# A change to a kernel

A Trainium2 kernel in raw Bass. Each change is traced through the code before it is run; then its result is given, and at the end why.

## The inputs

From the reference program:

~~~python
kernel_name = 'mk_xattn_ffn_d1_seqx_r4_5dd2bf'
~~~

The reference program's inputs, by name, type and shape:

~~~text
x: float32 [4, 1024, 256]
ctx_1024: float32 [4, 154, 256]
L0_xattn_Wq: float32 [256, 256]
L0_xattn_bq: float32 [256]
L0_xattn_Wk: float32 [256, 256]
L0_xattn_bk: float32 [256]
L0_xattn_Wv: float32 [256, 256]
L0_xattn_bv: float32 [256]
L0_xattn_Wo: float32 [256, 256]
L0_xattn_bo: float32 [256]
L0_ffn_router_w: float32 [256, 8]
L0_ffn_router_b: float32 [8]
L0_ffn_expert_up: float32 [8, 1024, 256]
L0_ffn_expert_down: float32 [8, 256, 1024]
~~~

## The kernel

This version passes the check below. Parts that the changes do not touch are left out, as marked.

~~~python
from contextlib import ExitStack
import concourse.bass as bass
from concourse import mybir
P = 128
B, S, D = 4, 1024, 256
SK = 154
H, HD = 16, 16
E, F = 8, 1024
DC = D // P
TOKENS = B * S
TILES = TOKENS // P
PAIRS = TILES // 2
BATCH_TILES = S // P
# ... lines 14 to 16 left out
COLS = H * SK
CHUNKS = -(-COLS // P)
PADDED = CHUNKS * P
GROUPS = [(c, o, n) for c in range(DC) for o, n in ((0, 3), (3, 3), (6, 2))]
SLOTS = 3
TURNS = CHUNKS // 4
VH = HD + 1
VCOLS = 3 * 2 * VH
KREST = SK - P
DOWN_AT = DC * F
EW = DOWN_AT + F // P * D
# ... lines 28 to 39 stand in the diff
F16 = mybir.dt.float16
BF16 = mybir.dt.bfloat16
I32 = mybir.dt.int32
ALU = mybir.AluOpType
ACT = mybir.ActivationFunctionType
# ... lines 45 to 51 stand in the diff
    for p in range(PAIRS + 2):
        late, mid, more = 0 <= p - 2 < PAIRS, 0 <= p - 1 < PAIRS, p + 1 < PAIRS
        for what, there in (("n2", late), ("at0", mid), ("x", more), ("at1", mid)):
# ... lines 55 to 71 left out
        return PJ_USE[p, what]
    return p * 5 + b + (PJ_USE[FIRST_BODY, what] - 5 * FIRST_BODY if what != "count" else PJ_USE[FIRST_BODY + 3, what] - 5 * (FIRST_BODY + 3))
def tile_there(t):
# ... lines 75 to 81 stand in the diff
        def sem(name):
            return ctx.enter_context(nc.semaphore(name))
        n2_dram = nc.dram_tensor("n2_dram", [TOKENS, D], F32, kind="Internal").ap()
# ... lines 85 to 87 left out
        W = sb("W", [P, E * EW])
        Vall = W[:, EARLY * EW:EARLY * EW + B * CHUNKS * VCOLS // 2].bitcast(BF16)
        KB = W[:, (EARLY + 1) * EW:(EARLY + 1) * EW + B * COLS]
        rest = W[:, (EARLY + 1) * EW + B * COLS:E * EW]
        wk_sb = rest[:, 0:512].rearrange("p (c n) -> p c n", c=DC)
        wv_sb = rest[:, 512:1024].rearrange("p (c n) -> p c n", c=DC)
        qT = rest[:, 1024:1536].rearrange("p (c t k) -> p c t k", c=DC, t=2)
        q_odd = rest[:, 1536:1792].rearrange("p (c k) -> p c k", c=DC)
        cst = sb("cst", [P, C_ALL])
        ident = cst[:, C_ID:C_ID + P]
        tri = sb("tri", [P, P], BF16)
        ones = sb("ones", [P, P], BF16)
        sel = sb("sel", [P, 4, SELW], BF16)
        wq_sb = sb("wq_sb", [P, DC, D])
        wo_sb = sb("wo_sb", [P, DC, D])
        wr_sb = sb("wr_sb", [P, DC, E])
        bq_sb = sb("bq_sb", [P, DC])
        bk_sb = sb("bk_sb", [P, DC])
# ... lines 106 to 114 stand in the diff
        xt = sb("xt", [P, 2, D])
        xn = sb("xn", [P, 2, D])
        xnT = sb("xnT", [P, 2, DC, P])
# ... lines 118 to 121 left out
        mx = sb("mx", [P, H])
        SX = sb("SX", [P, 2, PADDED])
        hi = sb("hi", [P, PADDED], F16)
# ... lines 125 to 132 stand in the diff
        atT = sb("atT", [P, DC, P])
        xr = sb("xr", [P, 2, D])
        x2 = sb("x2", [P, 2, D])
# ... lines 136 to 138 left out
        n2 = sb("n2", [P, 2, D])
# ... lines 140 to 142 left out
        T8 = BATCH_TILES
        rt = sb("rt", [P, 8, T8, E])
        rs = sb("rs", [P, 8, T8])
        Mb = sb("Mb", [P, T8, E], BF16)
        cnt = sb("cnt", [P, E])
# ... lines 148 to 158 stand in the diff
        xgT = lo[:, 4 * D:8 * D].bitcast(F32).rearrange("p (s c k) -> p s c k", s=2, c=DC)
        hh = SX[:, :, 0:F]
        hT = SX[:, :, F:2 * F]
        y = lo[:, 0:4 * D].bitcast(F32).rearrange("p (s d) -> p s d", s=2)
        banks = ctx.enter_context(nc.psum_tensor("banks", [P, 8, 512], F32))
        SC = [banks[:, s, :] for s in range(SLOTS)]
        PT = [banks[:, 3 + s, :] for s in range(2)]
        O = banks[:, 5, :]
        TR = banks[:, 6, :]
        PJ = banks[:, 7, :]
        UP = [[banks[:, 2 * s + u, :] for u in range(2)] for s in range(2)]
        HTp = [banks[:, 4 + s, :] for s in range(2)]
        XTp = banks[:, 6, :]
        Y = banks[:, 7, :]
        cst_in_s = sem("constants_loaded")
        ctx_in = sem("context_and_wk_loaded")
        wv_in = sem("wv_loaded")
        wts_in = sem("attention_weights_loaded")
# ... lines 177 to 186 stand in the diff
        list_set = sem("list_filler_made")
        x_loaded = sem("x_loaded")
        ln1_step = sem("ln1_step")
# ... lines 190 to 209 left out
        idg_ready = sem("rows_to_gather")
        ids_ready = sem("rows_to_add")
        gathered = [sem(f"gathered{s}") for s in range(GROUP)]
# ... lines 213 to 216 left out
        added = sem("rows_added")
        META_STEPS = 11
        block = ctx.enter_context(nc.Block())
# ... lines 220 to 225 stand in the diff
            nc.sync.sem_inc(n2_stored, 32)
            sp.dma_start(ctx_sb, ctxT.rearrange("(c p) b k -> p c b k", p=P)).then_inc(ctx_in, 16)
# ... lines 228 to 236 stand in the diff
                if not isinstance(p, int) or p > 0:
# ... lines 238 to 243 stand in the diff
            sp.dma_start(bq_sb[:], bq).then_inc(wts_in, 16)
            sp.dma_start(br_sb[:], br).then_inc(wts_in, 16)
            sp.dma_start(bo_bc[:], bo.unsqueeze(0).broadcast_to([P, D])).then_inc(wts_in, 16)
            def load_xr(m, par):
                if not tile_there(m):
                    return
                if not isinstance(m, int) or m > 1:
                    sp.wait_ge(ln2_step, 2 * m - 3)
                sp.dma_start(xr[:, par, :], x_tiles[bass.ds(m, 1)].rearrange("o p d -> p (o d)")).then_inc(xr_loaded[par], 16)
            def store(m, par):
                if not tile_there(m):
                    return
                sp.wait_ge(n2_done, m + 1)
                sp.wait_ge(x2_stored, 16 * m + 32)
                sp.wait_ge(n2_stored, 16 * m + 32)
                sp.dma_start(out_rows[bass.ds(m * P, P)], x2[:, par, :]).then_inc(x2_stored, 16)
                sp.dma_start(n2_dram[bass.ds(m * P, P)], n2[:, par, :]).then_inc(n2_stored, 16)
# ... lines 261 to 271 left out
            sp.wait_ge(s_full, 6 * 2 * BATCH_TILES)
# ... lines 273 to 277 left out
            sp.wait_ge(meta_step, META_STEPS)
            sp.wait_ge(scattered, 16 * 2 * TILES + 16)
            def load_rows(g):
                if not isinstance(g, int) or g > 0:
                    sp.wait_ge(idg_ready, GROUP * (g - 1) + 1)
                for j in range(GROUP):
                    t = g * GROUP + j
# ... lines 285 to 295 stand in the diff
            nc.gpsimd.memset(eps[:], EPS).then_inc(init_done, 1)
            nc.gpsimd.memset(gate[:], 0.0).then_inc(init_done, 1)
            nc.gpsimd.sem_inc(gate_step, 1)
            nc.gpsimd.memset(filler[:, :, 0], NOBODY).then_inc(list_set, 1)
            nc.gpsimd.memset(filler[:, :, 1], 0.0).then_inc(list_set, 1)
# ... lines 301 to 312 stand in the diff
            def rstd1(p):
                pool.wait_ge(ln1_step, LN1_STEPS * p + 2)
                nc.gpsimd.tensor_tensor(rs1[:], mv1[:, :, 1], eps[:], ALU.add).then_inc(ln1_rstd, 1)
                pool.wait_ge(ln1_rstd, 2 * p + 1)
                nc.gpsimd.tensor_tensor(rs1[:], rs1[:], half_pow[:], ALU.pow).then_inc(ln1_rstd, 1)
            def residual(m, par, nth):
                pool.wait_ge(xr_loaded[par], 16 * (nth + 1))
                nc.gpsimd.tensor_tensor(xr[:, par, :], xr[:, par, :], bo_bc[:], ALU.add).then_inc(xr_ready, 1)
            def rstd2(m):
                pool.wait_ge(ln2_step, 2 * m + 2)
                nc.gpsimd.tensor_tensor(rs2[:, 0:1], mv2[:, 1:2], eps[:, 0:1], ALU.add).then_inc(ln2_rstd, 1)
                pool.wait_ge(ln2_rstd, 2 * m + 1)
                nc.gpsimd.tensor_tensor(rs2[:, 1:2], rs2[:, 0:1], half_pow[:, 0:1], ALU.pow).then_inc(ln2_rstd, 1)
            def scatter(b, part):
                pool.wait_ge(rt_step, ROUTE_STEPS * (b + 1) + 1)
                gate_op(b * 4 + part)
                for t in range(part * T8 // 4, (part + 1) * T8 // 4):
                    for k in range(2):
                        pool.indirect_dma_start(
# ... lines 332 to 337 stand in the diff
                    if par == 0 and pair_there(p + 1):
                        rstd1(p + 1)
                    if tile_there(m):
# ... lines 341 to 363 left out
            def gather(t, j, count):
                pool.wait_ge(idg_ready, t + 1)
                if not isinstance(t, int) or t >= GROUP:
                    pool.wait_ge(xt_full, t - GROUP + 1)
                gate_op(count)
                pool.indirect_dma_start(
                    out=xg[:, j, :], out_offset=None, in_=n2_dram,
                    in_offset=bass.IndirectOffsetOnAxis(ap=idg[:, j, :], axis=0)).then_inc(gathered[j], 16)
            def add_rows(t, j, count):
                pool.wait_ge(y_done, t + 1)
                pool.wait_ge(ids_ready, t + 1)
                if not isinstance(t, int) or t > 0:
                    pool.wait_ge(added, 16 * t)
                gate_op(count)
                pool.indirect_dma_start(
                    out=out_rows, out_offset=bass.IndirectOffsetOnAxis(ap=ids[:, j % 2, :], axis=0),
                    in_=y[:, j % 2, :], in_offset=None, bounds_check=TOKENS - 1, oob_is_err=False,
                    compute_op=ALU.add).then_inc(added, 16)
            for t in range(AHEAD):
                gather(t, t, 4 * B + t)
            def group(g):
                for j in range(GROUP):
                    t = g * GROUP + j
# ... lines 387 to 398 stand in the diff
            pe.wait_ge(ctx_in, 48)
            for f in range(DC):
                for h in range(2):
                    for c in range(DC):
                        last = mm(banks[:, 2 * f + h, 0:2 * SK], wk_sb[:, c, f * P:(f + 1) * P],
                                  ctx_sb[:, c, 2 * h:2 * h + 2, :], start=c == 0, stop=c == DC - 1)
# ... lines 405 to 433 stand in the diff
                for t in range(2):
                    for c in range(DC):
                        last = nc.tensor.transpose(TR[:, (2 * t + c) * P:(2 * t + c + 1) * P],
                                                   xn[:, t, c * P:(c + 1) * P], ident)
                last.then_inc(tr_full, 1)
            def project_q(tr, use):
                pe.wait_ge(tr_empty, tr + 1)
                pe.wait_ge(pj_empty, use)
                for f in range(DC):
                    for c in range(DC):
                        last = mm(PJ[:, f * 2 * P:(f + 1) * 2 * P], wq_sb[:, c, f * P:(f + 1) * P],
                                  xnT[:, :, c, :], start=c == 0, stop=c == DC - 1, skip_group_check=True)
                last.then_inc(pj_full, 1)
# ... lines 447 to 455 left out
            def turn_probs(k, par, j):
                if not tile_there(k):
                    return
                heads = min(-(-(j + 1) * 4 * P // SK), H)
# ... lines 460 to 463 left out
                for c in range(4):
                    last = nc.tensor.transpose(PT[(par + j) % 2][:, c * P:(c + 1) * P],
                                               SX[:, par, (4 * j + c) * P:(4 * j + c + 1) * P], ident)
                last.then_inc(pt_full, 1)
            def weigh(k, par, pair, j):
# ... lines 469 to 474 left out
                for c in range(4 * j, 4 * j + 4):
                    h0 = P * c // SK
                    w = VH if h0 == H - 1 else 2 * VH
                    for n, (probs, part) in enumerate(((hi, 0), (hi, 1), (hi, 2), (lo, 0), (lo, 1))):
                        at = c * VCOLS + part * 2 * VH
                        last = mm(O[:, h0 * VH:h0 * VH + w], probs[:, c * P:(c + 1) * P],
# ... lines 481 to 483 left out
            def turn_attn(m, use):
                pe.wait_ge(attn_done, m + 1)
                pe.wait_ge(tr_empty, use)
                for c in range(DC):
                    last = nc.tensor.transpose(TR[:, c * P:(c + 1) * P], attn[:, c * P:(c + 1) * P], ident)
# ... lines 489 to 495 left out
            def turn_n2(p, use):
                pe.wait_ge(n2_done, 2 * p + 2)
                pe.wait_ge(tr_empty, use)
                for par in range(2):
                    for c in range(DC):
                        last = nc.tensor.transpose(TR[:, (2 * par + c) * P:(2 * par + c + 1) * P], n2[:, par, c * P:(c + 1) * P], ident)
                last.then_inc(tr_full, 1)
            def logits(tr, use):
                pe.wait_ge(tr_empty, tr + 1)
                pe.wait_ge(pj_empty, use)
                for c in range(DC):
                    last = mm(PJ[0:E, 0:2 * P], wr_sb[:, c, :], n2T[:, c, :], start=c == 0, stop=c == DC - 1)
                last.then_inc(pj_full, 1)
            def turn_logits():
                for t in range(2):
                    last = nc.tensor.transpose(PJ[:, t * E:(t + 1) * E], lgT[:, t * P:(t + 1) * P], ident[0:E, 0:E])
                last.then_inc(pj_full, 1)
            def count_experts(b, use):
# ... lines 514 to 516 left out
                for t in range(T8):
                    last = mm(PJ[:, (t + 1) * E:(T8 + 1) * E].rearrange("p (t e) -> p t e", e=E), ones[:],
# ... lines 519 to 521 left out
            def tick(p, par, b, routes=False):
# ... lines 523 to 525 left out
                late, mid, more = pair_there(p - 2), tile_there(m), pair_there(p + 1)
# ... lines 527 to 552 left out
            def body(p, b, routes=False):
                if pair_there(p):
                    pe.wait_ge(pj_empty, pj_use(p, b, "first") if isinstance(p, int) else pj_use(p, b, "first") - 1)
                tick(p, 0, b)
                if pair_there(p):
# ... lines 558 to 570 stand in the diff
            with pe.Fori(0, B - 1) as b:
                with pe.Fori(0, BATCH_PAIRS - 1) as j:
                    body(b * BATCH_PAIRS + j + FIRST_BODY, b)
                body(b * BATCH_PAIRS + (FIRST_BODY + BATCH_PAIRS - 1), b, routes=True)
            for p in range(LAST_BODY + 1, PAIRS + 2):
                body(p, B - 1, routes=p == PAIRS + 1)
            pe.wait_ge(pj_empty, pj_use(PAIRS + 1, B - 1, "count") + 1)
            pe.wait_ge(meta_step, META_STEPS)
            pe.wait_ge(experts_in, 32 * E)
            def turn_tokens(t, j, g):
# ... lines 581 to 583 left out
                for c in range(DC):
                    last = nc.tensor.transpose(XTp[:, c * P:(c + 1) * P], xg[:, j, c * P:(c + 1) * P], ident)
                last.then_inc(xt_full, 1)
            def up(t, par):
# ... lines 588 to 591 left out
                for u in range(2):
                    for c in range(DC):
                        last = mm(UP[par][u], xgT[:, par, c, :], W[:, bass.ds(v + (c * F + u * 512), 512)],
                                  start=c == 0, stop=c == DC - 1)
                    last.then_inc(up_full, 1)
                return v
            def turn_hidden(t, par):
                for u in range(2):
# ... lines 600 to 602 left out
                    for c in range(4):
                        k = 4 * u + c
                        last = nc.tensor.transpose(HTp[u][:, c * P:(c + 1) * P], hh[:, par, k * P:(k + 1) * P], ident)
                    last.then_inc(ht_full, 1)
            def down(t, par):
                v = pe.value_load(exw[0:1, bass.ds(t, 1)], min_val=0, max_val=(E - 1) * EW)
                for k in range(F // P):
# ... lines 610 to 615 left out
                    last = mm(Y[:, 0:D], hT[:, par, k * P:(k + 1) * P], W[:, bass.ds(v + (DOWN_AT + k * D), D)],
                              start=k == 0, stop=k == F // P - 1)
                last.then_inc(y_full, 1)
            def step(t, j, g, turn=True, more=True):
                turn_hidden(t, j % 2)
                if more:
                    up(t + 1, (j + 1) % 2)
                if turn:
                    turn_tokens(t + 2, (j + 2) % GROUP, g + (j + 2) // GROUP)
                down(t, j % 2)
            turn_tokens(0, 0, 0)
            up(0, 0)
# ... lines 628 to 655 stand in the diff
                    act.wait_ge(pj_full, before)
                A(xnT[:], TR[:].rearrange("p (t c k) -> p t c k", t=2, c=DC), ACT.Copy).then_inc(tr_empty, 1)
            def take_q(p, pj):
                act.wait_ge(pj_full, pj + 1)
                for f in range(DC):
                    A(qT[:, f, 0, :], PJ[:, f * 2 * P:f * 2 * P + P], ACT.Identity, bias=bq_sb[:, f:f + 1])
                    last = A(q_odd[:, f, :], PJ[:, f * 2 * P + P:(f + 1) * 2 * P], ACT.Identity, bias=bq_sb[:, f:f + 1])
                last.then_inc(pj_empty, 1)
            def take_q_odd(p, made):
# ... lines 665 to 667 left out
                A(qT[:, :, 1, :], q_odd, ACT.Copy).then_inc(q_ready, 1)
            def expo(n, par, g):
# ... lines 670 to 673 left out
                for h in range(w):
                    head = c * (H // DC) + o + h
                    last = A(SX[:, par, head * SK:(head + 1) * SK], SC[g % SLOTS][:, h * SK:(h + 1) * SK], ACT.Exp,
                             bias=mx[:, head:head + 1], scale=-1.0)
                last.then_inc(exp_done, 1)
            def take_hi(k, par, j):
# ... lines 680 to 684 left out
                A(hi[:, j * 4 * P:(j + 1) * 4 * P], PT[(par + j) % 2], ACT.Copy).then_inc(hi_done, 1)
            def take_atT(tr, before):
                act.wait_ge(tr_full, tr + 1)
                act.wait_ge(pj_full, before)
                A(atT[:], TR[:, 0:D].rearrange("p (c k) -> p c k", c=DC), ACT.Copy).then_inc(tr_empty, 1)
# ... lines 690 to 693 left out
            def take_lgT(pj):
                act.wait_ge(pj_full, pj + 1)
                A(lgT[:], PJ[0:E, 0:2 * P], ACT.Identity, bias=br_sb[:, 0:1]).then_inc(pj_empty, 1)
            def take_lg(pj, b, j):
                act.wait_ge(pj_full, pj + 1)
                act.wait_ge(rt_step, ROUTE_STEPS * b + 1)
                A(Lg[:, bass.ds(j * 2 * E, 2 * E)], PJ[:, 0:2 * E], ACT.Copy).then_inc(pj_empty, 1)
            def router_exp(b):
                act.wait_ge(rt_step, ROUTE_STEPS * b + 3)
                A(rt[:, 1], rt[:, 0], ACT.Exp).then_inc(rt_exp, 1)
            def tick(p, par, b, j, routes=False):
                n = p * 2 + par
                k, m = n - 1, n - 2
                late, mid, more = pair_there(p - 2), tile_there(m), pair_there(p + 1)
# ... lines 708 to 710 left out
                for g in range(6):
# ... lines 712 to 725 left out
                        take_lg(pj_use(p, b, "lgt"), b, j)
                    if g == 5 and par == 0 and more:
                        take_xnT(tr_use(p, "x"), before)
# ... lines 729 to 736 stand in the diff
                with act.Fori(0, BATCH_PAIRS - 1) as j:
                    body(b * BATCH_PAIRS + j + FIRST_BODY, b, j)
                body(b * BATCH_PAIRS + (FIRST_BODY + BATCH_PAIRS - 1), b, BATCH_PAIRS - 1, routes=True)
# ... lines 740 to 748 left out
            def take_xgT(t, par):
# ... lines 750 to 752 left out
                A(xgT[:, par], XTp[:, 0:D].rearrange("p (c k) -> p c k", c=DC), ACT.Copy).then_inc(xt_empty, 1)
            def gelu(t, par):
                for u in range(2):
                    act.wait_ge(up_full, 2 * t + u + 1)
                    if u == 0 and (not isinstance(t, int) or t > 1):
                        act.wait_ge(ht_full, 2 * (t - 1))
                    A(hh[:, par, u * 512:(u + 1) * 512], UP[par][u], ACT.Gelu).then_inc(gelu_done, 1)
            def take_hT(t, par):
                act.wait_ge(ht_full, 2 * t + 2)
                if not isinstance(t, int) or t > 1:
                    act.wait_ge(y_full, t - 1)
                A(hT[:, par, 4 * P:8 * P], HTp[1], ACT.Copy).then_inc(ht_act, 1)
            act.wait_ge(pv_done, TURNS * TILES)
            take_xgT(0, 0)
            gelu(0, 0)
            take_xgT(1, 1)
            def step(t, par):
                take_hT(t, par)
                gelu(t + 1, 1 - par)
# ... lines 772 to 827 stand in the diff
                V.bn_stats(st1[:, 1, :], xt[:, 1, :]).then_inc(ln1_step, 1)
            def ln1_aggr(p):
                V.bn_aggr(mv1[:, 0, :], st1[:, 0, :])
                V.bn_aggr(mv1[:, 1, :], st1[:, 1, :]).then_inc(ln1_step, 1)
            def ln1_apply(p, turned):
# ... lines 833 to 835 left out
                for t in range(2):
                    last = V.tensor_scalar(xn[:, t, :], xt[:, t, :], mv1[:, t, 0:1], rs1[:, t:t + 1], ALU.subtract, ALU.mult)
                last.then_inc(ln1_step, 1)
            def take_max(n, g):
# ... lines 840 to 844 left out
                V.tensor_reduce(mx[:, h:h + w], SC[g % SLOTS][:, 0:w * SK].rearrange("p (h k) -> p h k", k=SK), AX.X, ALU.min).then_inc(s_max, 1)
            def take_lo(k, par, j):
# ... lines 847 to 851 left out
                at = slice(j * 4 * P, (j + 1) * 4 * P)
                V.tensor_tensor(lo[:, at], PT[(par + j) % 2], hi[:, at], ALU.subtract).then_inc(pt_empty, 1)
            def normalise(k, turned):
                Ov = O[:, 0:H * VH].rearrange("p (h v) -> p h v", v=VH)
                dve.wait_ge(pv_done, TURNS * (k + 1))
                V.reciprocal(rden[:], Ov[:, :, HD]).then_inc(rden_done, 1)
# ... lines 858 to 860 left out
                V.tensor_tensor(attn[:].rearrange("p (h d) -> p h d", h=H), Ov[:, :, 0:HD],
                                rden[:].unsqueeze(2).broadcast_to([P, H, HD]), ALU.mult).then_inc(attn_done, 1)
# ... lines 863 to 878 left out
            def tick(p, par, b, routes=False):
                n = p * 2 + par
                k, m = n - 1, n - 2
                more, mid = par == 0 and pair_there(p + 1), tile_there(m)
# ... lines 883 to 914 left out
            def route(b, part, lg, count):
                steps = ROUTE_AT[part]
                def link(ins):
                    nonlocal steps
                    steps += 1
                    ins.then_inc(rt_step, 1)
                    dve.wait_ge(rt_step, ROUTE_STEPS * b + steps + 1)
# ... lines 922 to 949 left out
                if part == 4:
                    dve.wait_ge(pj_full, count + 1)
                    link(V.tensor_tensor(row, PJ[:, 0:T8 * E].rearrange("p (t e) -> p t e", e=E), over_t(cnt[:]), ALU.add))
                    V.tensor_tensor(cnt[:], cnt[:], PJ[:, T8 * E:(T8 + 1) * E], ALU.add).then_inc(pj_empty, 1)
                    link(V.tensor_tensor(row, row, over_t(cst[:, C_BASE:C_BASE + E]), ALU.add))
                    dve.wait_ge(scattered, 16 * 2 * T8 * b + 16)
# ... lines 956 to 959 left out
                    for k, w in enumerate((w1, w2)):
                        V.tensor_copy(ent[:, :, k, 0], tok[:])
                        V.tensor_copy(ent[:, :, k, 1], w)
                    link(V.tensor_scalar(tok[:], tok[:], float(S), None, ALU.add))
                assert steps == (ROUTE_AT + (ROUTE_STEPS,))[part + 1], steps
# ... lines 965 to 974 stand in the diff
                with dve.Fori(0, BATCH_PAIRS - 1) as j:
                    body(b * BATCH_PAIRS + j + FIRST_BODY, b)
                body(b * BATCH_PAIRS + (FIRST_BODY + BATCH_PAIRS - 1), b, routes=True)
            for p in range(LAST_BODY + 1, PAIRS + 2):
                body(p, B - 1, routes=p == PAIRS + 1)
            steps = 0
            def link(ins):
                nonlocal steps
                steps += 1
# ... lines 984 to 1004 stand in the diff
            link(V.tensor_scalar(within, within, float(P), None, ALU.mult))
            link(V.scalar_tensor_tensor(off[:], expert, float(LIST), within, ALU.mult, ALU.add))
            assert steps == META_STEPS
            def rows_to_gather(t, j, g):
                dve.wait_ge(lst_loaded, 16 * GROUP * (g + 1))
                if not isinstance(g, int) or g > 0:
                    dve.wait_ge(gathered[j], 16 * g)
                V.tensor_scalar(idg[:, j, :], lst[:, bass.ds(t, 1), 0], float(TOKENS - 1), None, ALU.min).then_inc(idg_ready, 1)
            def rows_to_add(t, par):
                if not isinstance(t, int) or t > 1:
                    dve.wait_ge(added, 16 * (t - 1))
                V.tensor_scalar(ids[:, par, :], lst[:, bass.ds(t, 1), 0], 0.0, None, ALU.max).then_inc(ids_ready, 1)
            def take_hT(t, par):
                dve.wait_ge(ht_full, 2 * t + 1)
                if not isinstance(t, int) or t > 1:
                    dve.wait_ge(y_full, t - 1)
                V.tensor_copy(hT[:, par, 0:4 * P], HTp[0]).then_inc(ht_dve, 1)
            def take_y(t, par):
                dve.wait_ge(y_full, t + 1)
                if not isinstance(t, int) or t > 1:
                    dve.wait_ge(added, 16 * (t - 1))
# ... lines 1026 to 1043 stand in the diff
    from concourse.bass_utils import run_bass_kernel_spmd
    g = {k: np.asarray(v) for k, v in inputs.items()}
    cst = np.zeros((P, C_ALL), np.float32)
    p = np.arange(P)
    cst[:, C_ID:C_ID + P] = np.eye(P)
    cst[:, C_TRI:C_TRI + P] = p[:, None] < p[None, :]
    cst[:, C_HM:C_HM + H // DC] = (p[:, None] // HD == np.arange(H // DC)[None, :]) * -HD ** -0.5
# ... lines 1051 to 1064 stand in the diff
        return np.ascontiguousarray(v.reshape(DC, P).T)
    arrays = {
        "x": np.ascontiguousarray(g["x"]),
        "ctxT": np.ascontiguousarray(g["ctx_1024"].transpose(2, 0, 1)),
        "wqT": T(g["L0_xattn_Wq"]), "bq": cols(g["L0_xattn_bq"]),
        "wkT": T(g["L0_xattn_Wk"]), "bk": cols(g["L0_xattn_bk"]),
# ... lines 1071 to 1082 left out
~~~

## The check

Each version is built for the chip and then run in the instruction-level simulator with its race detector on. The run must end, and the outputs must be finite and agree with the reference within bounds. A version can fail by a data race, a semaphore race, a deadlock, NaN or inf, wrong values, a read of memory that it has not written, or a refusal by the build. The simulator fills memory that was never written with NaN and refuses most reads of bytes that still belong to an earlier tile. The race detector takes semaphore waits and drains, with what follows from them, as order. Queue order serves between TensorE's matmuls and transposes, except in the row-tile case below; on another engine it does not order a compute instruction's write after an earlier compute instruction's read, whatever the distance. It also counts as data races, when nothing orders them, two engines on one PSUM bank and 32-partition quadrant, reads included; two matmuls from different row tiles of one tiling mode into one bank and quadrant; and two Pool instructions in which different Q7 cores both read or both write the same 16 partitions, the cores being counted from each operand's start partition. A wait on an engine's compute instruction covers its earlier compute instructions. Most reads of SBUF or PSUM bytes last written under another tensor's name are refused, padding included.

## Change 1, to the kernel above

~~~diff
--- before.py
+++ after.py
@@ -28,12 +28,14 @@
 LIST = TOKENS
 BLOCKS = 2 * TOKENS // P + E - 1
 GROUP = 4
-STEPS = -(-BLOCKS // GROUP) * GROUP
+FULL = (BLOCKS - 3) // GROUP
+TABLE = -(-BLOCKS // GROUP) * GROUP
 AHEAD = 3
+assert FULL * GROUP + AHEAD == BLOCKS
 LIST_ROWS = E * LIST + 8 * P
 NOBODY = 2.0 * TOKENS
 EARLY = 4
-C_ID, C_TRI, C_HM, C_DESC, C_BASE, C_TOK, C_J, C_M = 0, 128, 256, 264, 272, 280, 288, 288 + STEPS
+C_ID, C_TRI, C_HM, C_DESC, C_BASE, C_TOK, C_J, C_M = 0, 128, 256, 264, 272, 280, 288, 288 + TABLE
 C_ALL = C_M + 32
 SELW = 282
 F32 = mybir.dt.float32
@@ -45,7 +47,6 @@
 AX = mybir.AxisListType
 LN1_STEPS = 3
 ROUTE_STEPS = 24
-V_STEPS = 10
 ROUTE_AT = (0, 2, 5, 11, 17)
 def bank_uses():
     turned, projected = {(-1, "x"): 0}, {(-1, "q"): 0}
@@ -75,7 +76,7 @@
     return not isinstance(t, int) or 0 <= t < TILES
 def pair_there(p):
     return not isinstance(p, int) or 0 <= p < PAIRS
-def bass_xattn_moe(nc, x, ctxT, wqT, bq, wkT, bk, wvT, bv, woT, bo, wr, br, upT, dnT, cst_in, sel_in, out):
+def bass_xattn_moe(nc, x, ctxT, wqT, bq, wkT, bk, wvT, bv, woT, bo, wr, br, upT, dnT, cst_in, sel_in_dram, out):
     with ExitStack() as ctx:
         def sb(name, shape, dt=F32):
             return ctx.enter_context(nc.sbuf_tensor(name, shape, dt))
@@ -106,9 +107,8 @@
         br_sb = sb("br_sb", [E, 1])
         bo_bc = sb("bo_bc", [P, D])
         bv_bc = sb("bv_bc", [P, D])
-        v_f = sb("v_f", [P, D])
-        v_r = sb("v_r", [P, D])
-        vp = [sb("vp0", [P, 3, H, VH], BF16), sb("vp1", [KREST, 3, H, VH], BF16)]
+        vp = sb("vp", [P, 2, B, 3, H, VH], BF16)
+        bkm = sb("bkm", [P, H // DC])
         half_pow = sb("half_pow", [P, 2])
         eps = sb("eps", [P, 2])
         gate = sb("gate", [P, 2])
@@ -125,8 +125,9 @@
         lo = sb("lo", [P, PADDED], F16)
         early = SX[:].rearrange("p s n -> p (s n)")
         ctx_sb = early[:, 0:DC * B * SK].rearrange("p (c b k) -> p c b k", c=DC, b=B)
-        kT = early[:, 1232:1232 + DC * B * SK].rearrange("p (c b k) -> p c b k", c=DC, b=B)
-        sel_f = early[:, 2464:2464 + 4 * SELW].rearrange("p (a x) -> p a x", a=4)
+        sel_f = early[:, 1232:1232 + 4 * SELW].rearrange("p (a x) -> p a x", a=4)
+        v_f = hi[:, 0:8 * D].bitcast(F32).rearrange("p (s x) -> p s x", s=2)
+        v_r = lo[:, 0:8 * D].bitcast(F32).rearrange("p (s x) -> p s x", s=2)
         filler = early[:, 3600:3600 + 2 * LIST_ROWS // P].rearrange("p (n a) -> p n a", a=2)
         rden = sb("rden", [P, H])
         attn = sb("attn", [P, D])
@@ -148,11 +149,11 @@
         tok = sb("tok", [P, T8])
         ent = sb("ent", [P, T8, 2, 2])
         pos = sb("pos", [P, 2, T8], I32)
-        meta = sb("meta", [1, 4, STEPS])
+        meta = sb("meta", [1, 4, TABLE])
         blk = sb("blk", [1, 4, E])
-        exw = sb("exw", [1, STEPS], I32)
-        off = sb("off", [1, STEPS], I32)
-        lst = sb("lst", [P, STEPS, 2])
+        exw = sb("exw", [1, TABLE], I32)
+        off = sb("off", [1, TABLE], I32)
+        lst = sb("lst", [P, TABLE, 2])
         idg = sb("idg", [P, GROUP, 1], I32)
         ids = sb("ids", [P, 2, 1], I32)
         xg = hi[:, 0:GROUP * 2 * D].bitcast(F32).rearrange("p (s d) -> p s d", s=GROUP)
@@ -177,10 +178,12 @@
         experts_in = sem("experts_loaded")
         init_done = sem("constants_made")
         k_ps = sem("k_in_psum")
-        kT_done = sem("kT_done")
-        KB_done = sem("KB_done")
+        bias_done = sem("key_biases_masked")
+        KB_act, KB_dve = sem("keys_by_act"), sem("keys_by_dve")
         v_ps = sem("v_in_psum")
-        v_step = sem("value_parts_step")
+        v_add, v_sub, v_last = sem("values_whole"), sem("values_less_first_part"), sem("third_parts")
+        v_p0, v_p1 = sem("first_parts"), sem("second_parts")
+        sel_in, sel_made = sem("row_picks_loaded"), sem("row_picks_made")
         vsel_ps = sem("chunk_values_in_psum")
         vst_a = sem("chunk_values_by_act")
         vst_d = sem("chunk_values_by_dve")
@@ -220,6 +223,14 @@
         def load_expert(engine, e):
             engine.dma_start(W[:, e * EW:e * EW + DOWN_AT].rearrange("p (c f) -> p c f", c=DC), upT[e].rearrange("(c p) f -> p c f", p=P)).then_inc(experts_in, 16)
             engine.dma_start(W[:, e * EW + DOWN_AT:(e + 1) * EW].rearrange("p (k d) -> p k d", d=D), dnT[e].rearrange("(k p) d -> p k d", p=P)).then_inc(experts_in, 16)
+        KBv = KB.rearrange("p (b c h k) -> p b c h k", b=B, c=DC, k=SK)
+        Vallv = Vall.rearrange("p (b x) -> p b x", b=B)
+        def keys_in_psum(f):
+            return banks[:, 2 * f:2 * f + 2, 0:2 * SK].rearrange("p h (b k) -> p h b k", b=2)
+        def part(b, a):
+            return vp[:, :, b, a, :, 0:HD]
+        def heads(v):
+            return v.rearrange("p (w h d) -> p w h d", w=2, h=H)
         @block.sync
         def _(sp):
             nc.sync.sem_inc(x2_stored, 32)
@@ -228,9 +239,6 @@
             sp.dma_start(wk_sb, wkT.rearrange("(c p) n -> p c n", p=P)).then_inc(ctx_in, 16)
             sp.dma_start(bk_sb[:], bk).then_inc(ctx_in, 16)
             sp.dma_start(cst[:], cst_in).then_inc(cst_in_s, 16)
-            sp.dma_start(sel_f, sel_in).then_inc(cst_in_s, 16)
-            sp.dma_start(wv_sb, wvT.rearrange("(c p) n -> p c n", p=P)).then_inc(wv_in, 16)
-            sp.dma_start(bv_bc[:], bv.unsqueeze(0).broadcast_to([P, D])).then_inc(wv_in, 16)
             def load_x(p):
                 if not pair_there(p):
                     return
@@ -238,6 +246,9 @@
                     sp.wait_ge(ln1_step, LN1_STEPS * p)
                 sp.dma_start(xt[:], x_tiles[bass.ds(p * 2, 2)].rearrange("t p d -> p t d")).then_inc(x_loaded, 16)
             load_x(0)
+            sp.dma_start(wv_sb, wvT.rearrange("(c p) n -> p c n", p=P)).then_inc(wv_in, 16)
+            sp.dma_start(bv_bc[:], bv.unsqueeze(0).broadcast_to([P, D])).then_inc(wv_in, 16)
+            sp.dma_start(sel_f, sel_in_dram).then_inc(sel_in, 16)
             sp.dma_start(wq_sb[:], wqT.rearrange("(c p) n -> p c n", p=P)).then_inc(wts_in, 16)
             sp.dma_start(wo_sb[:], woT.rearrange("(c p) n -> p c n", p=P)).then_inc(wts_in, 16)
             sp.dma_start(wr_sb[:], wr.rearrange("(c p) n -> p c n", p=P)).then_inc(wts_in, 16)
@@ -285,11 +296,11 @@
                     v = sp.value_load(off[0:1, bass.ds(t, 1)], min_val=0, max_val=LIST_ROWS - P)
                     sp.dma_start(lst[:, bass.ds(t, 1), :].rearrange("p o a -> p (o a)"), list_dram[bass.ds(v, P)]).then_inc(lst_loaded, 16)
             load_rows(0)
-            with sp.Fori(1, STEPS // GROUP) as g:
+            with sp.Fori(1, TABLE // GROUP) as g:
                 load_rows(g)
             sp.wait_ge(x2_stored, 16 * (TILES + 2))
             sp.wait_ge(n2_stored, 16 * (TILES + 2))
-            sp.wait_ge(added, 16 * STEPS)
+            sp.wait_ge(added, 16 * BLOCKS)
         @block.gpsimd
         def _(pool):
             nc.gpsimd.memset(half_pow[:], -0.5).then_inc(init_done, 1)
@@ -301,12 +312,7 @@
             pool.wait_ge(list_set, 2)
             pool.dma_start(list_dram.rearrange("(p n) a -> p n a", p=P), filler).then_inc(scattered, 16)
             pool.wait_ge(scattered, 16)
-            pool.wait_ge(KB_done, 16)
-            pool.wait_ge(v_ps, 2 * B)
-            nc.gpsimd.memset(SX[:, 1, COLS:PADDED], 0.0).then_inc(init_done, 1)
-            nc.gpsimd.memset(SX[:, 0, COLS:PADDED], 0.0).then_inc(init_done, 1)
-            pool.wait_ge(init_done, 5)
-            pool.wait_ge(wts_in, 96)
+            pool.wait_ge(init_done, 3)
             def gate_op(nth):
                 pool.wait_ge(gate_step, nth + 1)
                 nc.gpsimd.tensor_tensor(gate[:, 1:2], gate[:, 0:1], gate[:, 0:1], ALU.add).then_inc(gate_step, 1)
@@ -332,6 +338,12 @@
                             out=list_dram, out_offset=bass.IndirectOffsetOnAxis(ap=pos[:, k, t:t + 1], axis=0),
                             in_=ent[:, t, k, :], in_offset=None).then_inc(scattered, 16)
             rstd1(0)
+            pool.wait_ge(sel_made, 1)
+            pool.wait_ge(v_ps, 2 * B)
+            nc.gpsimd.memset(SX[:, 1, COLS:PADDED], 0.0).then_inc(init_done, 1)
+            nc.gpsimd.memset(SX[:, 0, COLS:PADDED], 0.0).then_inc(init_done, 1)
+            pool.wait_ge(init_done, 5)
+            pool.wait_ge(wts_in, 96)
             def body(p, routed=None, parts=()):
                 for par in range(2):
                     m = p * 2 - 2 + par
@@ -387,12 +399,10 @@
                     gather(t + AHEAD, (j + AHEAD) % GROUP, 4 * B + AHEAD + 2 * t)
                     add_rows(t, j, 4 * B + AHEAD + 2 * t + 1)
             group(0)
-            with pool.Fori(1, STEPS // GROUP - 1) as g:
+            with pool.Fori(1, FULL) as g:
                 group(g)
-            t = STEPS - GROUP
-            gather(t + AHEAD, AHEAD, 4 * B + AHEAD + 2 * t)
-            for j in range(GROUP):
-                add_rows(t + j, j, 4 * B + AHEAD + 2 * t + 1 + j)
+            for t in range(FULL * GROUP, BLOCKS):
+                add_rows(t, t % GROUP, 4 * B + t + BLOCKS)
         @block.tensor
         def _(pe):
             mm = nc.tensor.matmul
@@ -405,29 +415,27 @@
                     last.then_inc(k_ps, 1)
             pe.wait_ge(wv_in, 32)
             for b in range(B):
-                for kb, n in ((0, P), (1, KREST)):
+                for kb in range(2):
                     for c in range(DC):
-                        last = mm(banks[0:n, 4 + b, kb * D:(kb + 1) * D], ctx_sb[:, c, b, kb * P:kb * P + n],
+                        last = mm(banks[:, 4 + b, kb * D:(kb + 1) * D], ctx_sb[:, c, b, kb * KREST:kb * KREST + P],
                                   wv_sb[:, c, :], start=c == 0, stop=c == DC - 1)
                     last.then_inc(v_ps, 1)
-            for b in range(B):
-                pe.wait_ge(v_step, V_STEPS * (b + 1))
-                if b == 0:
-                    pe.wait_ge(kT_done, 4)
-                else:
-                    pe.wait_ge(vst_a, 2 * b)
-                    pe.wait_ge(vst_d, 2 * b)
+            def pick_values():
+                pe.wait_ge(v_last, B)
+                pe.wait_ge(sel_made, 1)
+                pe.wait_ge(KB_act, H // 2)
+                pe.wait_ge(KB_dve, H // 2)
                 for c in range(CHUNKS):
+                    if c >= 4:
+                        pe.wait_ge(vst_a if c % 2 == 0 else vst_d, c // 2 - 1)
                     h0, k0 = divmod(P * c, SK)
                     for slot in range(2):
                         h = min(h0 + slot, H - 1)
-                        o = banks[:, c // 5, (c % 5) * VCOLS:(c % 5 + 1) * VCOLS].rearrange(
-                            "p (a s v) -> p a s v", a=3, s=2)[:, :, slot, :]
-                        for kb, n in ((0, P), (1, KREST)):
-                            last = mm(o, sel[0:n, 2 * kb + slot, k0:k0 + P], vp[kb][:, :, h, :],
-                                      start=kb == 0 and slot == 0 and c % 5 == 0, stop=kb == 1, skip_group_check=True)
-                    if c % 5 == 4:
-                        last.then_inc(vsel_ps, 1)
+                        o = banks[:, c % 4, 0:B * VCOLS].rearrange("p (b a s v) -> p b a s v", b=B, a=3, s=2)[:, :, :, slot, :]
+                        for kb in range(2):
+                            last = mm(o, sel[:, 2 * kb + slot, k0:k0 + P], vp[:, kb, :, :, h, :],
+                                      start=kb == 0 and slot == 0, stop=kb == 1, skip_group_check=True)
+                    last.then_inc(vsel_ps, 1)
             def turn_x(p, use):
                 pe.wait_ge(ln1_step, LN1_STEPS * (p + 1))
                 pe.wait_ge(tr_empty, use)
@@ -558,13 +566,14 @@
                     pe.wait_ge(q_ready, p + 1)
                 tick(p, 1, b, routes)
             pe.wait_ge(wts_in, 96)
-            pe.wait_ge(cst_in_s, 32)
+            pe.wait_ge(cst_in_s, 16)
+            pe.wait_ge(v_add, B)
             turn_x(0, 0)
             project_q(0, 0)
+            pick_values()
             pe.wait_ge(pj_empty, 1)
-            pe.wait_ge(KB_done, 16)
-            pe.wait_ge(vst_a, 2 * B)
-            pe.wait_ge(vst_d, 2 * B)
+            pe.wait_ge(vst_a, CHUNKS // 2)
+            pe.wait_ge(vst_d, CHUNKS // 2)
             pe.wait_ge(init_done, 5)
             for p in range(FIRST_BODY):
                 body(p, 0)
@@ -628,28 +637,14 @@
             turn_tokens(1, 1, 0)
             for j in range(GROUP):
                 step(j, j, 0)
-            with pe.Fori(1, STEPS // GROUP - 1) as g:
+            with pe.Fori(1, FULL) as g:
                 for j in range(GROUP):
                     step(g * GROUP + j, j, g)
-            for j in range(GROUP):
-                step(STEPS - GROUP + j, j, STEPS // GROUP - 1, turn=j < GROUP - 2, more=j < GROUP - 1)
+            for t in range(FULL * GROUP, BLOCKS):
+                step(t, t % GROUP, FULL, turn=t + 2 < BLOCKS, more=t + 1 < BLOCKS)
         @block.scalar
         def _(act):
             A = nc.scalar.activation
-            for e in range(EARLY):
-                load_expert(act, e)
-            act.wait_ge(ctx_in, 48)
-            for f in range(DC):
-                for h in range(2):
-                    act.wait_ge(k_ps, 2 * f + h + 1)
-                    A(kT[:, f, 2 * h:2 * h + 2, :], banks[:, 2 * f + h, 0:2 * SK].rearrange("p (b k) -> p b k", b=2), ACT.Identity,
-                      bias=bk_sb[:, f:f + 1]).then_inc(kT_done, 1)
-            for b in range(B):
-                for g in range(2):
-                    act.wait_ge(vsel_ps, 4 * b + g + 1)
-                    at = (b * CHUNKS + g * 5) * VCOLS
-                    A(Vall[:, at:at + 5 * VCOLS], banks[:, g, 0:5 * VCOLS], ACT.Copy).then_inc(vst_a, 1)
-            act.wait_ge(wts_in, 96)
             def take_xnT(tr, before):
                 act.wait_ge(tr_full, tr + 1)
                 if before is not None:
@@ -729,8 +724,26 @@
             def body(p, b, j, routes=False):
                 tick(p, 0, b, j)
                 tick(p, 1, b, j, routes)
+            act.wait_ge(bias_done, 1)
+            act.wait_ge(k_ps, 2)
+            for h in range(H // DC):
+                A(KBv[:, :, 0, h, :].rearrange("p (a b) k -> p a b k", a=2), keys_in_psum(0), ACT.Identity, bias=bkm[:, h:h + 1],
+                  scale=cst[:, C_HM + h:C_HM + h + 1]).then_inc(KB_act, 1)
+            for b in range(B + 1):
+                if b < B:
+                    act.wait_ge(v_add, b + 1)
+                    A(part(b, 0), heads(v_f[:, b % 2]), ACT.Copy).then_inc(v_p0, 1)
+                if b > 0:
+                    act.wait_ge(v_sub, b)
+                    A(part(b - 1, 1), heads(v_r[:, (b - 1) % 2]), ACT.Copy).then_inc(v_p1, 1)
+            act.wait_ge(wts_in, 96)
+            for e in range(EARLY):
+                load_expert(act, e)
             take_xnT(0, None)
             take_q(0, 0)
+            for c in range(0, CHUNKS, 2):
+                act.wait_ge(vsel_ps, c + 1)
+                A(Vallv[:, :, c * VCOLS:(c + 1) * VCOLS], banks[:, c % 4, 0:B * VCOLS].rearrange("p (b x) -> p b x", b=B), ACT.Copy).then_inc(vst_a, 1)
             for p in range(FIRST_BODY):
                 body(p, 0, 0)
             with act.Fori(0, B - 1) as b:
@@ -772,56 +785,17 @@
                 take_xgT(t + 2, par)
             step(0, 0)
             step(1, 1)
-            with act.Fori(1, STEPS // 2 - 1) as s:
+            with act.Fori(1, (BLOCKS - 3) // 2) as s:
                 step(s * 2, 0)
                 step(s * 2 + 1, 1)
-            take_hT(STEPS - 2, 0)
-            gelu(STEPS - 1, 1)
-            take_hT(STEPS - 1, 1)
+            step(BLOCKS - 3, 0)
+            take_hT(BLOCKS - 2, 1)
+            gelu(BLOCKS - 1, 0)
+            take_hT(BLOCKS - 1, 0)
         @block.vector
         def _(dve):
             V = nc.vector
             V.sem_inc(rt_step, 1)
-            dve.wait_ge(cst_in_s, 32)
-            V.memset(ones[:], 1.0)
-            V.tensor_copy(tri[:], cst[:, C_TRI:C_TRI + P])
-            V.tensor_copy(sel[:], sel_f)
-            V.tensor_copy(tok[:], cst[:, C_TOK:C_TOK + T8])
-            V.memset(cnt[:], 0.0)
-            for v in vp:
-                V.memset(v[:, 0, :, HD:VH], 1.0)
-                V.memset(v[:, 1:3, :, HD:VH], 0.0)
-            dve.wait_ge(kT_done, 4)
-            KBv = KB.rearrange("p (b c h k) -> p b c h k", b=B, c=DC, k=SK)
-            for f in range(DC):
-                for h in range(H // DC):
-                    V.tensor_scalar(KBv[:, :, f, h, :], kT[:, f], cst[:, C_HM + h:C_HM + h + 1], None, ALU.mult).then_inc(KB_done, 1)
-            dve.wait_ge(wv_in, 32)
-            for b in range(B):
-                steps = V_STEPS * b
-                def link(ins):
-                    nonlocal steps
-                    steps += 1
-                    ins.then_inc(v_step, 1)
-                    dve.wait_ge(v_step, steps)
-                for kb, n in ((0, P), (1, KREST)):
-                    dve.wait_ge(v_ps, 2 * b + 2)
-                    if b > 0 and kb == 0:
-                        dve.wait_ge(vsel_ps, 4 * b)
-                    part = [vp[kb][0:n, a, :, 0:HD] for a in range(3)]
-                    whole = v_f[0:n, :].rearrange("p (h d) -> p h d", h=H)
-                    rest = v_r[0:n, :].rearrange("p (h d) -> p h d", h=H)
-                    link(V.tensor_tensor(v_f[0:n, :], banks[0:n, 4 + b, kb * D:(kb + 1) * D], bv_bc[0:n, :], ALU.add))
-                    link(V.tensor_copy(part[0], whole))
-                    link(V.tensor_tensor(rest, whole, part[0], ALU.subtract))
-                    link(V.tensor_copy(part[1], rest))
-                    link(V.tensor_tensor(part[2], rest, part[1], ALU.subtract))
-                for g in range(2, 4):
-                    dve.wait_ge(vsel_ps, 4 * b + g + 1)
-                    at = (b * CHUNKS + g * 5) * VCOLS
-                    V.tensor_copy(Vall[:, at:at + 5 * VCOLS], banks[:, g, 0:5 * VCOLS]).then_inc(vst_d, 1)
-            dve.wait_ge(wts_in, 96)
-            dve.wait_ge(init_done, 5)
             def ln1_stats(p):
                 dve.wait_ge(x_loaded, 16 * p + 16)
                 V.bn_stats(st1[:, 0, :], xt[:, 0, :])
@@ -965,10 +939,48 @@
             def sums_waited():
                 V.tensor_tensor(spare[:], eps[:, 0:1], eps[:, 0:1], ALU.add)
             ln1_sums_waited = ln2_sums_waited = sums_waited
+            V.memset(ones[:], 1.0)
+            V.memset(cnt[:], 0.0)
+            for w in range(2):
+                V.memset(vp[:, w, :, 0, :, HD:VH], 1.0)
+                V.memset(vp[:, w, :, 1, :, HD:VH], 0.0)
+                V.memset(vp[:, w, :, 2, :, HD:VH], 0.0)
+            dve.wait_ge(cst_in_s, 16)
+            dve.wait_ge(ctx_in, 48)
+            mask = cst[:, C_HM:C_HM + H // DC]
+            V.tensor_scalar(bkm[:], mask, bk_sb[:, 0:1], None, ALU.mult).then_inc(bias_done, 1)
+            V.tensor_copy(tri[:], cst[:, C_TRI:C_TRI + P])
+            V.tensor_copy(tok[:], cst[:, C_TOK:C_TOK + T8])
             ln1_stats(0)
             dve.wait_ge(ln1_step, 1)
             ln1_aggr(0)
+            dve.wait_ge(k_ps, 2 * DC)
+            for h in range(H // DC):
+                V.tensor_scalar(KBv[:, :, 1, h, :].rearrange("p (a b) k -> p a b k", a=2), keys_in_psum(1),
+                                bk_sb[:, 1:2], mask[:, h:h + 1], ALU.add, ALU.mult).then_inc(KB_dve, 1)
             ln1_apply(0, None)
+            dve.wait_ge(sel_in, 16)
+            V.tensor_copy(sel[:], sel_f).then_inc(sel_made, 1)
+            dve.wait_ge(wv_in, 32)
+            for b in range(B + 2):
+                if b < B:
+                    dve.wait_ge(v_ps, 2 * b + 2)
+                    if b > 1:
+                        dve.wait_ge(v_sub, b - 1)
+                    V.tensor_tensor(v_f[:, b % 2].rearrange("p (w d) -> p w d", w=2), banks[:, 4 + b, :].rearrange("p (w d) -> p w d", w=2),
+                                    bv_bc[:].unsqueeze(1).broadcast_to([P, 2, D]), ALU.add).then_inc(v_add, 1)
+                if 0 < b <= B:
+                    dve.wait_ge(v_p0, b)
+                    if b > 2:
+                        dve.wait_ge(v_last, b - 2)
+                    V.tensor_tensor(heads(v_r[:, (b - 1) % 2]), heads(v_f[:, (b - 1) % 2]), part(b - 1, 0), ALU.subtract).then_inc(v_sub, 1)
+                if b > 1:
+                    dve.wait_ge(v_p1, b - 1)
+                    V.tensor_tensor(part(b - 2, 2), heads(v_r[:, b % 2]), part(b - 2, 1), ALU.subtract).then_inc(v_last, 1)
+            for c in range(1, CHUNKS, 2):
+                dve.wait_ge(vsel_ps, c + 1)
+                V.tensor_copy(Vallv[:, :, c * VCOLS:(c + 1) * VCOLS], banks[:, c % 4, 0:B * VCOLS].rearrange("p (b x) -> p b x", b=B)).then_inc(vst_d, 1)
+            dve.wait_ge(init_done, 5)
             for p in range(FIRST_BODY):
                 body(p, 0)
             with dve.Fori(0, B - 1) as b:
@@ -984,21 +996,21 @@
                 ins.then_inc(meta_step, 1)
                 dve.wait_ge(meta_step, steps)
             row0 = SX[0:1, 0, :]
-            past = row0[:, 0:STEPS * (E - 1)].rearrange("p (j e) -> p j e", e=E - 1)
-            past_n = row0[:, 512:512 + STEPS * (E - 1)].rearrange("p (j e) -> p j e", e=E - 1)
+            past = row0[:, 0:TABLE * (E - 1)].rearrange("p (j e) -> p j e", e=E - 1)
+            past_n = row0[:, 512:512 + TABLE * (E - 1)].rearrange("p (j e) -> p j e", e=E - 1)
             over = row0[:, 1024:1024 + E * 32].rearrange("p (e m) -> p e m", e=E)
             blocks, ends, unit = (blk[0:1, a, :] for a in range(3))
             expert, start, within = (meta[0:1, a, :] for a in range(3))
-            js = cst[0:1, C_J:C_J + STEPS]
+            js = cst[0:1, C_J:C_J + TABLE]
             V.memset(unit, 1.0)
             link(V.tensor_tensor(over, cnt[0:1, :].unsqueeze(2).broadcast_to([1, E, 32]),
                                  cst[0:1, C_M:C_M + 32].unsqueeze(1).broadcast_to([1, E, 32]), ALU.is_gt))
             link(V.tensor_reduce(blocks, over, AX.X, ALU.add))
             link(V.tensor_tensor_scan(ends, unit, blocks, 0.0, ALU.mult, ALU.add))
-            link(V.tensor_tensor(past, js.unsqueeze(2).broadcast_to([1, STEPS, E - 1]),
-                                 ends[:, 0:E - 1].unsqueeze(1).broadcast_to([1, STEPS, E - 1]), ALU.is_ge))
+            link(V.tensor_tensor(past, js.unsqueeze(2).broadcast_to([1, TABLE, E - 1]),
+                                 ends[:, 0:E - 1].unsqueeze(1).broadcast_to([1, TABLE, E - 1]), ALU.is_ge))
             link(V.tensor_reduce(expert, past, AX.X, ALU.add))
-            link(V.tensor_tensor(past_n, past, blocks[:, 0:E - 1].unsqueeze(1).broadcast_to([1, STEPS, E - 1]), ALU.mult))
+            link(V.tensor_tensor(past_n, past, blocks[:, 0:E - 1].unsqueeze(1).broadcast_to([1, TABLE, E - 1]), ALU.mult))
             link(V.tensor_reduce(start, past_n, AX.X, ALU.add))
             link(V.tensor_scalar(exw[:], expert, float(EW), None, ALU.mult))
             link(V.tensor_tensor(within, js, start, ALU.subtract))
@@ -1026,18 +1038,20 @@
                 V.tensor_scalar(y[:, par, :], Y[:, 0:D], lst[:, bass.ds(t, 1), 1], None, ALU.mult).then_inc(y_done, 1)
             for t in range(AHEAD):
                 rows_to_gather(t, t, 0)
-            def group(g, more=True):
+            def group(g):
                 for j in range(GROUP):
                     t = g * GROUP + j
-                    if more or j + AHEAD < GROUP:
-                        rows_to_gather(t + AHEAD, (j + AHEAD) % GROUP, g + (j + AHEAD) // GROUP)
+                    rows_to_gather(t + AHEAD, (j + AHEAD) % GROUP, g + (j + AHEAD) // GROUP)
                     take_hT(t, j % 2)
                     rows_to_add(t, j % 2)
                     take_y(t, j % 2)
             group(0)
-            with dve.Fori(1, STEPS // GROUP - 1) as g:
+            with dve.Fori(1, FULL) as g:
                 group(g)
-            group(STEPS // GROUP - 1, more=False)
+            for t in range(FULL * GROUP, BLOCKS):
+                take_hT(t, t % 2)
+                rows_to_add(t, t % 2)
+                take_y(t, t % 2)
 def kernel(**inputs):
     import numpy as np
     import concourse.bacc as bacc
@@ -1051,14 +1065,14 @@
     cst[:, C_DESC:C_DESC + E] = E - np.arange(E)
     cst[:, C_BASE:C_BASE + E] = LIST * np.arange(E)
     cst[:, C_TOK:C_TOK + BATCH_TILES] = P * np.arange(BATCH_TILES)[None, :] + p[:, None]
-    cst[:, C_J:C_J + STEPS] = np.arange(STEPS)
+    cst[:, C_J:C_J + TABLE] = np.arange(TABLE)
     cst[:, C_M:C_M + 32] = P * np.arange(32)
     xs = np.arange(SELW)
     sel = np.zeros((P, 4, SELW), np.float32)
     for kb in range(2):
         for slot in range(2):
-            sel[:, 2 * kb + slot] = (kb * P + p)[:, None] == xs[None, :] - slot * SK
-    sel[KREST:, 2:] = 0
+            sel[:, 2 * kb + slot] = (kb * KREST + p)[:, None] == xs[None, :] - slot * SK
+    sel[:P - KREST, 2:] = 0
     def T(a):
         return np.ascontiguousarray(np.swapaxes(a, -1, -2))
     def cols(v):
~~~

### Trace

1. Hunks in order.
 - Constants: STEPS becomes TABLE and FULL; V_STEPS is dropped; `sel_in` the parameter becomes `sel_in_dram`.
 - SBUF: v_f and v_r move into hi and lo, vp grows to all four batches, bkm is new, kT is gone, sel_f moves inside SX.
 - Semaphores: kT_done, KB_done and v_step give way to bias_done, KB_act, KB_dve, v_add, v_sub, v_last, v_p0, v_p1, sel_in and sel_made.
 - SP: wv, bv and sel load after x; final wait is `16 * BLOCKS`.
 - Pool: SX padding memsets move after `rstd1(0)`; shorter tail.
 - PE: 128-row value blocks, pick_values on banks 0 to 3, new waits, new tail.
 - ACT and DVE: new prologues and tails. Host: sel rows.

2. Block counts. BLOCKS = 64 + 8 - 1 = 71, TABLE = 72, FULL = 17, and 17*4 + 3 = 71 meets the assert. Can 72 blocks be needed? The sum of ceil(n_e/128) with total 8192 is at most floor((8192 + 8*127)/128) = 71. The dropped block is always empty.

3. Tail of the expert phase.
 - Pool: gathers 0..2, then t+3 over t = 0..67, ending at 70. Gate counts: t = 67 uses 16+3+134 = 153 and 154; the tail uses 16+68+71 = 155, then 156 and 157. Contiguous.
 - PE: `step(68, 0, 17, turn 70, up 69)`, `step(69, 1, ...)` with up(70, 0), `step(70, 2, ...)` with neither.
 - ACT: s = 1..33 reaches t = 67, then step(68, 0) does gelu(69, 1) and take_xgT(70, 0); take_hT(69, 1), gelu(70, 0), take_hT(70, 0) follow.
 - DVE: rows_to_gather reaches 70 with slot 2, g = 17; it waits gathered[2] >= 272, and slot 2 has had 17 gathers (2..66). Lists: 16*4*18 = 16*72 loads are made.
 - SP: load_rows(17) needs idg_ready 65 of 71; the end needs added 16*71, which 71 adds give. No count is short.

4. Space. vp is 2*4*3*16*17*2 = 13056 bytes against 3264 before; v_f and v_r give back 2048; bkm costs 32. Growth is 7776. The visible large tensors: W 131072, SX 20480, hi and lo 10240, vp 13056, weights and biases about 6200, x/xn/xnT 6144, xr/x2/n2 6144, attn/atT 2048, sel/tri/ones/cst 4336, rt 2048 with small tables about 3100. With n2T and lgT at about 3 KiB and other small tensors, the total is near 208,700 bytes against about 212,800 (the Trainium skill's about 208 KiB usable on SBUF). A few declarations are left out, so the total cannot be closed; their later uses (st, mv, rs, spare, Lg) are small.

5. Overlays in SX. ctx_sb is 0:1232, sel_f 1232:2360, filler 3600:4128, padding 2464:2560 and 5024:5120. Nothing overlaps. Does the first Exp into SX overtake the read of sel_f? PE waits sel_made in pick_values before any score matmul, and init_done 5 follows Pool's `wait_ge(scattered, 16)`, so the filler read is covered too.

6. Keys. PE writes banks 0,1 for f=0 and 2,3 for f=1, with k_ps at 4. ACT waits 2 and reads banks 0,1; DVE waits 4 and reads 2,3. ACT gives mask*x + mask*bk0, DVE gives (x + bk1)*mask, the same value as before. bias_done carries DVE's waits on cst and bk to ACT. Views have three free dims, 2*2*154 both sides. pick_values waits for 8 and 8 before overwriting the banks.

7. Value matmuls. Block 1 holds keys 26..153, all 128 partitions. The host sets `kb * KREST + p` and zeroes rows below 102, leaving p = 102..127, keys 128..153; each key is picked once. vp is written on every partition, so the zero rows multiply finite numbers.

8. Value-part ring, b by hand.
 - b=0: DVE adds into v_f[0].
 - b=1: adds v_f[1], waits v_p0 1, writes v_r[0].
 - b=2: waits v_sub 1 and has v_p0 1, so both readers of v_f[0] are finished; adds v_f[0]; waits v_p0 2, writes v_r[1]; waits v_p1 1, writes the third part of batch 0.
 - b=3: v_sub 2; v_f[1]; v_last 1 and v_p1 1 cover both readers of v_r[0]; then v_p1 2.
 - b=4: v_p0 4, v_last 2, v_r[1], v_p1 3. b=5: v_p1 4.
 Is DVE's own read of v_f behind a wait? v_p0 >= b follows ACT's wait on v_add b; v_p1 follows v_sub likewise. ACT makes v_p0 b+1 before waiting v_sub b, so neither stalls.

9. hi and lo reused. v_f is 8*256 fp16 = 1024 fp32, two slots of 512. take_hi and take_lo follow PE transposes (pt_full), issued after `pe.wait_ge(v_last, B)`, which covers DVE's reads and, through v_p0 and v_p1, ACT's.

10. Chunk picks. Output uses 4*102 = 408 columns of one bank. `start` only on kb 0, slot 0 clears the bank's bits; slot 0 kb 1 adds; slot 1 kb 0 finds clear bits and overwrites; slot 1 kb 1 adds. That is the idiom of the Trainium skill's PSUM page. Reuse: c=4 waits vst_a 1 (chunk 0), c=5 vst_d 1 (chunk 1), c=6 vst_a 2, c=19 vst_d 8 (chunks 1..15). Final waits 10 and 10. ACT holds banks 0,2 and DVE 1,3, so no bank is shared. Vallv's batch stride is 2040, agreeing with CHUNKS * VCOLS.

11. ln1_step 3 comes before DVE's value loop, and Pool's rstd1(0) needs init_done 3 and ln1_step 2. ACT reaches take_xnT after its ring, take_q after project_q, then copies chunks while PE picks. No cycle. DVE lost its wts_in wait; PE and Pool keep theirs, and the bv_bc reader waits wv_in 32.

12. Names. `part` and `heads` are shadowed only inside nested functions in the printed lines. The caller of the renamed parameter is left out, so a keyword call cannot be excluded.

13. Weighing: no printed line fails. The riskiest new access is the v_f/v_r ring in hi and lo, closed by the v_sub, v_last, v_p0 and v_p1 waits. Residual risk lies in the SBUF total and the unprinted call. The forecast is a pass.

Verdict before the run: it passes the check (chance of passing: 87 in 100).

### Result

The version passed the check.

## Why change 1 passed

A near version deadlocked:

~~~text
DeadlockException: Deadlock detected!
simulate(): machine quiescent with 37 timeline(s) still parked — deadlock:
  core 0 I-1200: parked on SemWait { wait: SyncWait { sync_type: semaphore, id: 100, ant_name: Some("constants_loaded"), wait_mode: sem_ge_imm, wait_value: Some(32), wait_reg: None }, receive_overhead_ns: 12 }
  core 0 I-487: parked on SemWait { wait: SyncWait { sync_type: semaphore, id: 123, ant_name: Some("ln1_step"), wait_mode: sem_ge_imm, wait_value: Some(5), wait_reg: None }, receive_overhead_ns: 35 }
[cut]
~~~

From that version to this one:

~~~diff
--- before.py
+++ after.py
@@ -567,5 +567,5 @@
                 tick(p, 1, b, routes)
             pe.wait_ge(wts_in, 96)
-            pe.wait_ge(cst_in_s, 32)
+            pe.wait_ge(cst_in_s, 16)
             pe.wait_ge(v_add, B)
             turn_x(0, 0)
~~~

The count most easily broken was that of `constants_loaded`. In the old kernel SP added 16 for `cst` and 16 for `sel_f`, so waits for 32 were met. The change moves the second load to its own semaphore: `sp.dma_start(sel_f, sel_in_dram).then_inc(sel_in, 16)`. Only the `cst` load still raises `cst_in_s`, and its final value is 16. `pe.wait_ge(cst_in_s, 16)` keeps the remaining PE wait within reach.

The near version differs only in having `pe.wait_ge(cst_in_s, 32)` there. Its message shows I-1200 parked on `constants_loaded` with wait value 32, which is this wait. PE then never reaches `turn_x(0, 0)` or `pick_values()`, so `vsel_ps` stays at 0 and DVE's wait for `vsel_ps` 2 before chunk 1 is never met. DVE has by then raised `ln1_step` to 3. I-487 waits for 5, which matches `rstd1(1)` on Pool, `LN1_STEPS * p + 2` at p = 1; the message does not name the engine, so that match is likely only. The rule, from the code and the message, is that a semaphore wait above the sum of all increments never ends. The same wait would also hang on a chip (not run).

The trace in hindsight. The forecast was right. Step 11 walked the prologue order and found no cycle, and steps 8 and 10 closed the value ring and the chunk reuse; those counts recompute. The trace did not recount `cst_in_s`: step 11 never sets the 16 left after `sel_f` moved against PE's wait, so the near version's fault would have passed its "No cycle". Step 4 rested on left-out declarations and estimated sizes. Step 12 left the call of the renamed parameter open. The pass settles both for the build and the simulator.

To carry over. When a change moves a load from a shared semaphore to a new one, add up the increments that remain and compare them with every wait on the old semaphore, on every engine.
